# A change to a kernel

A Trainium2 kernel in raw Bass. Each change is traced through the code before it is run; then its result is given, and at the end why.

## The inputs

The reference program's inputs, by name, type and shape:

~~~text
x: float32 [4, 512, 512]
ctx_2048: float32 [4, 64, 512]
mask_BxS2_ik0: int32 [4, 64]
g_xattn: float32 [1]
g_ffn: float32 [1]
L0_xattn_Wq: float32 [512, 512]
L0_xattn_bq: float32 [512]
L0_xattn_Wk: float32 [512, 512]
L0_xattn_bk: float32 [512]
L0_xattn_Wv: float32 [512, 512]
L0_xattn_bv: float32 [512]
L0_xattn_Wo: float32 [512, 512]
L0_xattn_bo: float32 [512]
L0_xattn_ln_gamma: float32 [512]
L0_xattn_ln_beta: float32 [512]
L0_xattn_residual_scale: float32 []
L0_ffn_gate_weight: float32 [8, 512]
L0_ffn_gate_up_proj: float32 [8, 2048, 512]
L0_ffn_down_proj: float32 [8, 512, 1024]
~~~

## The kernel

This version passes the check below. Parts that the changes do not touch are left out, as marked.

~~~python
import concourse.bass as bass
from concourse import mybir
from contextlib import ExitStack
ALU = mybir.AluOpType
ACT = mybir.ActivationFunctionType
AX = mybir.AxisListType
# ... lines 7 to 12 stand in the diff
NB = 4
S = 512
TT = S // P
NT = NB * TT
TOK = NB * S
T = 64
CT = (NB + 1) * T
NH, HD = 16, 32
PAIRS = NH // 2
E = 8
I = 1024
TOPK = 2
GU = 4
DH = 2
PW = 4 * 512
IC = I // P
MAXT = TOK * TOPK // P + E - 1
SLOTT = MAXT + 1
EPS = 1e-5
# ... lines 32 to 37 stand in the diff
        def sb(name, shape, dt=F32, scope=st):
            return scope.enter_context(nc.sbuf_tensor(name, shape, dt))
# ... lines 40 to 47 stand in the diff
        logits = sb("logits", [P, NT, E])
        gate_w = sb("gate_w", [P, KC, E])
# ... lines 50 to 66 stand in the diff
        wkv_hi = sb("wkv_hi", [P, 2, KC, H], F32R, kvw)
        wkv_lo = sb("wkv_lo", [P, 2, KC, H], F32R, kvw)
        kvw.close()
        xt_hi = sb("xt_hi", [P, KC, S], F32R, pa)
        xt_lo = sb("xt_lo", [P, KC, S], F32R, pa)
        q_hi = sb("q_hi", [P, KC, S], F32R, pa)
        q_lo = sb("q_lo", [P, KC, S], F32R, pa)
# ... lines 74 to 78 left out
        ex_hi = sb("ex_hi", [P, 2, S], F32R, pa)
        ex_lo = sb("ex_lo", [P, 2, S], F32R, pa)
# ... lines 81 to 83 left out
        kbd_hi = sb("kbd_hi", [P, KC, P], F32R, pa)
# ... lines 85 to 96 left out
        o_n = sb("o_n", [P, 2, S], F32, pa)
# ... lines 98 to 116 left out
        pe_ = ExitStack()
        raw = sb("raw", [P, GU + DH, PW], F32, pe_)
        g_hi = sb("g_hi", [P, GU, KC, 512], F32R, pe_)
# ... lines 120 to 126 stand in the diff
        hid = sb("hid", [P, GU, 256], F32, pe_)
        hd_hi = sb("hd_hi", [P, IC, P], F32R, pe_)
        hd_lo = sb("hd_lo", [P, IC, P], F32R, pe_)
        y_sb = sb("y_sb", [P, H], F32, pe_)
# ... lines 131 to 175 stand in the diff
        pe_.close()
        def f32(ap):
            return ap.bitcast(F32)
        wload = [sem(f"attn_weights{w}_loaded") for w in range(4)]
        cload, xload, rload, crload, setup = (sem(n) for n in
            ("constants_loaded", "x_loaded", "residual_loaded", "context_loaded", "pool_setup"))
        gates_ready, w_hi_done, w_lo_done = sem("gates_ready"), sem("attn_w_hi"), sem("attn_w_lo")
        dset = sem("vector_setup")
        ln_bias, ln_stats, ln_mean, ln_var, ln_rstd, hs_done = (sem(n) for n in
            ("ln_bias", "ln_stats", "ln_mean", "ln_var", "ln_rstd", "hs_done"))
        xt_tr, xt_h, xt_l = sem("xt_transposed"), sem("xt_hi_done"), sem("xt_lo_done")
        c_h, c_l, kv_mm, kv_sb, k_h, k_l, v_h, v_l = (sem(n) for n in
            ("context_hi", "context_lo", "kv_product", "kv_biased", "k_hi_placed", "k_lo_placed",
             "v_hi_placed", "v_lo_placed"))
        q_mm, q_h, q_l = sem("q_product"), sem("q_hi_done"), sem("q_lo_done")
        s_mm, s_clip, s_exp, e_h, e_l = (sem(n) for n in
            ("scores_product", "scores_clipped", "exp_done", "exp_hi_done", "exp_lo_done"))
        pair_mm, o_ev, den_c, den_r, r_h, r_l, r_mm, o_nd, o_h, o_l = (sem(n) for n in
            ("pair_product", "context_copied", "sums_copied", "sums_inverted", "inverse_hi", "inverse_lo",
             "inverse_spread", "context_normalised", "o_hi_done", "o_lo_done"))
        d_mm, d_ready, dstats, dmean, dvar, drstd, dgam, xb_done, x1_done = (sem(n) for n in
            ("delta_product", "delta_scaled", "delta_stats", "delta_mean", "delta_var", "delta_rstd",
             "delta_gamma", "x_with_beta", "x1_done"))
        hstats, hmean, hvar, hrstd, h_done = (sem(n) for n in ("h_stats", "h_mean", "h_var", "h_rstd", "h_done"))
# ... lines 200 to 205 stand in the diff
        idx_0, idx_g, idx_s, gath, scat = (sem(n) for n in ("first_index", "gather_index", "scatter_index", "rows_gathered", "rows_scattered"))
        gt_tr, gt_h, gt_l = sem("slot_rows_transposed"), sem("slot_rows_hi"), sem("slot_rows_lo")
        gu_mm, silu_done, hid_done, hd_tr, hd_h, hd_l = (sem(n) for n in
            ("gate_up_product", "silu_done", "hidden_done", "hidden_transposed", "hidden_hi", "hidden_lo"))
        y_mm, y_ready, y_free = sem("down_product"), sem("y_ready"), sem("y_added")
        block = st.enter_context(nc.Block())
        def product3(eng, psum, a_hi, a_lo, b_hi, b_lo, n=KC, first=True, last=True):
            for k in range(n):
                for j, (a, b) in enumerate(((a_hi, b_hi), (a_hi, b_lo), (a_lo, b_hi))):
                    mm = eng.matmul(psum, a(k), b(k), start=(first and k == 0 and j == 0),
                                    stop=(last and k == n - 1 and j == 2))
            return mm
# ... lines 218 to 223 left out
        def _(sp):
            sp.sem_inc(x1_store, 16 * TT)
            sp.sem_inc(h_store, 16 * TT)
            sp.dma_start(c_raw[:, :, :], ctx_t).then_inc(crload, 16)
            for w in range(2):
                sp.dma_start(raw[:, w, :], w_attn[w]).then_inc(wload[w], 16)
            sp.dma_start(xs[:, :, :], x_b[0]).then_inc(xload, 16)
            for w in range(2, 4):
                sp.dma_start(raw[:, w, :], w_attn[w]).then_inc(wload[w], 16)
            sp.wait_ge(w_lo_done, 4)
            def stores(n):
                for t in range(TT):
                    sp.wait_ge(x1_done, n * TT + t + 1)
                    sp.dma_start(out_rows[n * TT + t], xr[:, t, :]).then_inc(x1_store, 16)
                    sp.wait_ge(h_done, n * TT + t + 1)
                    sp.dma_start(h_rows[n * TT + t], dh[:, t, :]).then_inc(h_store, 16)
            def batch(b, back, front):
                if front:
                    sp.wait_ge(hs_done, b * TT + TT)
                    sp.dma_start(xs[:, :, :], x_b[b + 1]).then_inc(xload, 16)
                if back:
                    stores(b - 1)
                sp.wait_ge(x1_store, (b + 1) * 16 * TT)
                sp.dma_start(xr[:, :, :], x_b[b]).then_inc(rload, 16)
            batch(0, False, True)
# ... lines 249 to 260 stand in the diff
                    sp.dma_start(raw[:, p, :], w_exp[e, p]).then_inc(raw_in[p], 16)
                for p in range(DH):
                    sp.wait_ge(dn_split, (e - 1) * DH + p + 1)
                    sp.dma_start(raw[:, GU + p, :], w_exp[e, GU + p]).then_inc(raw_in[GU + p], 16)
        @block.gpsimd
        def _(pool):
            pool.memset(ident[:, :], 0.0).then_inc(setup, 1)
            pool.wait_ge(setup, 1)
            pool.affine_select(out=ident[:, :], in_=ident[:, :], compare_op=ALU.not_equal, fill=1.0,
                               base=0, pattern=[[-1, P]], channel_multiplier=1).then_inc(setup, 1)
            pool.memset(mhalf[:, :], -0.5).then_inc(setup, 1)
            for tile in (kbd_hi, kbd_lo, vbd_hi, vbd_lo, hsel):
# ... lines 273 to 277 left out
            pool.affine_select(out=bsel[:, :, :, :], in_=rden[:, :].rearrange("p (m a d) -> p m a d", m=KC, a=4),
                               compare_op=ALU.is_equal,
                               fill=0.0, base=0, pattern=[[-4, KC], [-1, 4], [0, HD]],
# ... lines 281 to 286 stand in the diff
                pool.wait_ge(ln_rstd, n + 1)
                pool.tensor_tensor(nm_a[:, :], mn_a[:, :], rs_a[:, :], ALU.mult).then_inc(ln_bias, 1)
            def o_low(n, m):
                pool.wait_ge(o_h, n * KC + m + 1)
                pool.tensor_tensor(o_lo[:, m, :], o_n[:, m % 2, :], f32(o_hi[:, m, :]), ALU.subtract).then_inc(o_l, 1)
            def add_beta(n, t):
                pool.wait_ge(rload, (n + 1) * 16)
                pool.tensor_tensor(xr[:, t, :], xr[:, t, :], rows[:, 3, :], ALU.add).then_inc(xb_done, 1)
# ... lines 295 to 300 left out
            def batch(b, back, front):
                for s in range(PAIRS + 1):
                    if s < PAIRS:
                        pool.wait_ge(e_h, b * PAIRS + s + 1)
                        pool.tensor_tensor(ex_lo[:, s % 2, :], ex[:, s % 2, :], f32(ex_hi[:, s % 2, :]),
                                           ALU.subtract).then_inc(e_l, 1)
                    if s == 0 and back:
                        for m in range(KC):
                            o_low(b - 1, m)
# ... lines 310 to 314 left out
                        ln_inverse(b + 1)
                    if s in (1, 2) and back:
                        add_beta(b - 1, 2 * s - 2)
# ... lines 318 to 330 stand in the diff
                if t < TT:
# ... lines 332 to 359 stand in the diff
                                        in_offset=bass.IndirectOffsetOnAxis(ap=g_idx[:, 0:1], axis=0)
                                        ).then_inc(gath, 16)
            pool.tensor_copy(g_idx[:, :], slot_idx[:, 0:1]).then_inc(idx_0, 1)
            pool.wait_ge(idx_0, 1)
            gather()
            with pool.Fori(0, used) as g:
# ... lines 366 to 371 stand in the diff
                gather()
                plain(pool)
                pool.wait_ge(y_ready, g + 2)
                pool.tensor_copy(s_idx[:, :], slot_idx[:, bass.ds(g, 1)]).then_inc(idx_s, 1)
                plain(pool)
                pool.wait_ge(idx_s, g + 1)
                pool.indirect_dma_start(out=out[:, :],
                                        out_offset=bass.IndirectOffsetOnAxis(ap=s_idx[:, 0:1], axis=0),
                                        in_=y_sb[:, :], in_offset=None,
                                        compute_op=ALU.add).then_inc(scat, 16)
                pool.wait_ge(scat, g * 16 + 16)
                pool.sem_inc(y_free, 1)
# ... lines 384 to 386 left out
        def _(dve):
            dve.sem_inc(hd_l, 2)
            dve.sem_inc(lg_done, TT)
# ... lines 390 to 392 left out
            def split_weight(w):
                hi, lo = (a[:, w % 2, :, :].rearrange("p k n -> p (k n)")
# ... lines 395 to 443 left out
            def normalise(n, m):
                dve.wait_ge(r_mm, n * KC + m + 1)
                dve.wait_ge(o_ev, n * KC + m + 1)
                if m >= 2:
                    dve.wait_ge(o_l, n * KC + m - 1)
                dve.tensor_tensor(o_n[:, m % 2, :], bank[3 - m % 2][:, :], o_un[:, m, :], ALU.mult).then_inc(o_nd, 1)
# ... lines 450 to 532 left out
            for h in range(2):
                dve.tensor_tensor(k_all[:, 2 * h:2 * h + 2, :], bank[6 + h][:, :].rearrange("p (k t) -> p k t", k=2),
                                  bcol[:, 1, 2 * h:2 * h + 2].unsqueeze(2).to_broadcast([P, 2, NB * T]),
                                  ALU.add).then_inc(kv_sb, 1)
            split_weight(2)
            dve.wait_ge(kv_mm, 2)
            for place in range(NB + 1):
                dve.tensor_tensor(v_all[:, place, :], bank[2 + (place - 1) % NB][:, :], rows[:, 0, :],
                                  ALU.add).then_inc(kv_sb, 1)
# ... lines 542 to 546 left out
            q_low(0, 1)
            split_weight(3)
            batch(0, False, True)
# ... lines 550 to 557 stand in the diff
                if 1 <= t <= TT:
                    residual(NB - 1, t - 1)
                if t >= 2:
# ... lines 561 to 566 stand in the diff
                ins.then_inc(rt, 1)
# ... lines 568 to 601 stand in the diff
            link(dve.tensor_tensor(trm[:, :, :], tri[:, :, :],
# ... lines 603 to 633 stand in the diff
            link(dve.tensor_tensor(tabf[:, 0:SLOTT - 1, 1], tabf[:, 1:SLOTT, 0], tabf[:, 0:SLOTT - 1, 0], ALU.subtract))
            link(dve.tensor_copy(tabf[:, 1:SLOTT, 2], tabf[:, 0:SLOTT - 1, 1]))
# ... lines 636 to 658 stand in the diff
                last = dve.value_load(tile_tab[0:1, bass.ds(g, 1), 1:2].rearrange("p a b -> p (a b)"), min_val=0, max_val=1)
                first = dve.value_load(tile_tab[0:1, bass.ds(g, 1), 2:3].rearrange("p a b -> p (a b)"), min_val=0, max_val=1)
                def hidden_lo(p):
                    dve.wait_ge(hd_h, g * GU + p + 1)
                    dve.tensor_tensor(hd_lo[:, 2 * p:2 * p + 2, :].rearrange("p k n -> p (k n)"),
                                      bank[4 + p % 2][:, 0:256],
                                      f32(hd_hi[:, 2 * p:2 * p + 2, :].rearrange("p k n -> p (k n)")),
                                      ALU.subtract).then_inc(hd_l, 1)
                for p in range(GU):
                    dve.wait_ge(silu_done, g * GU + p + 1)
                    dve.tensor_tensor(hid[:, p, :], silu[:, p, :], bank[p][:, 256:512], ALU.mult).then_inc(hid_done, 1)
                    if p >= 1:
                        hidden_lo(p - 1)
                    with dve.If(last):
                        dve.wait_ge(gu_hi, expert * GU + GU + p + 1)
                        split_lo(g_lo[:, p, :, :], g_hi[:, p, :, :], p, gu_split)
                    if p < DH:
                        with dve.If(first):
                            dve.wait_ge(dn_h, expert * DH + p + 1)
# ... lines 678 to 683 left out
        def _(act):
# ... lines 685 to 692 left out
            def split_weight(w):
                act.wait_ge(wload[w], 16)
                hi = (wkv_hi if w < 2 else w_hi)[:, w % 2, :, :].rearrange("p k n -> p (k n)")
# ... lines 696 to 722 left out
            def h_copy(n, t):
                act.wait_ge(h_tr, n * TT + t + 1)
                act.activation(ht[:, t % 2, :, :].rearrange("p k n -> p (k n)"), bank[t % 2][:, :],
                               ACT.Copy).then_inc(h_ev, 1)
            def batch(b, back, front):
                for s in range(PAIRS + 1):
# ... lines 729 to 750 left out
                    if s == PAIRS and front:
                        act.wait_ge(s_mm, b * PAIRS + PAIRS)
                        k_high(b + 1)
                    if s >= 5 and back:
                        h_copy(b - 1, s - 5)
                    if s >= 2 and s % 2 == 0:
                        act.wait_ge(pair_mm, b * PAIRS + s)
                        if s == PAIRS:
                            act.activation(den[:, :], bank[7][0:NH, :], ACT.Copy, scale=1.0 + 1e-8).then_inc(den_c, 1)
                        act.activation(o_un[:, s // 2 - 1, :], bank[6][:, :], ACT.Copy).then_inc(o_ev, 1)
                    if s == PAIRS and front:
# ... lines 762 to 764 left out
            act.wait_ge(cload, 80)
            act.activation(tg[:, 0:2], gsc[:, 0:2], ACT.Tanh).then_inc(gates_ready, 1)
            normalise_x(0)
# ... lines 768 to 774 stand in the diff
            q_high(0, 0)
            q_high(0, 1)
            split_weight(3)
            batch(0, False, True)
            with act.Fori(1, NB - 1) as b:
                batch(b, True, True)
# ... lines 781 to 803 stand in the diff
                                   bank[4 + p % 2][:, 0:256], ACT.Copy).then_inc(hd_h, 1)
                for p in range(GU):
                    act.wait_ge(gu_mm, g * GU + p + 1)
# ... lines 807 to 809 left out
                    with act.If(last):
                        act.wait_ge(raw_in[p], expert * 16 + 32)
                        split_hi(g_hi[:, p, :, :], p, gu_hi)
                    if p < DH:
                        with act.If(first):
                            act.wait_ge(raw_in[GU + p], expert * 16 + 16)
                            split_hi(dn_hi[:, p, :, :], GU + p, dn_h)
                hidden_hi(GU - 1)
                act.wait_ge(gt_tr, g + 2)
# ... lines 819 to 825 stand in the diff
            pe.wait_ge(setup, 12)
            def x_transposes(n, b):
                pe.wait_ge(hs_done, n * TT + TT)
                if b is not None:
                    pe.wait_ge(lg_done, b * TT)
# ... lines 831 to 851 left out
            def pv(b, s, back):
# ... lines 853 to 860 left out
                product3(pe, bank[6][:, :],
                         lambda k: vbd_hi[:, m, j, :, :].rearrange("p a d -> p (a d)"),
                         lambda k: vbd_lo[:, m, j, :, :].rearrange("p a d -> p (a d)"),
                         lambda k: ex_hi[:, j, :], lambda k: ex_lo[:, j, :], n=1, first=(j == 0), last=(j == 1))
                at = NH - 2 - 2 * s
                for a, e_ in enumerate((ex_hi, ex_lo)):
                    mm = pe.matmul(bank[7][:, :], hsel[:, at:at + P], e_[:, j, :],
                                   start=(s == 0 and a == 0), stop=(s == PAIRS - 1 and a == 1))
                mm.then_inc(pair_mm, 1)
            def spread(n, m):
                if m == 0:
                    pe.wait_ge(r_l, n + 1)
                if m >= 2:
                    pe.wait_ge(o_nd, n * KC + m - 1)
                for a, r_ in enumerate((r_hi, r_lo)):
# ... lines 876 to 889 stand in the diff
                    pe.wait_ge(lg_done, n * TT + TT + t - 1)
                for k in range(KC):
                    tr = pe.transpose(bank[t % 2][:, k * P:(k + 1) * P], dh[:, t, k * P:(k + 1) * P], ident[:, :])
                tr.then_inc(h_tr, 1)
            def router(n, t):
                pe.wait_ge(h_ev, n * TT + t + 1)
                for k in range(KC):
                    mm = pe.matmul(bank[t % 2][:, 0:E], ht[:, t % 2, k, :], gate_w[:, k, :],
                                   start=(k == 0), stop=(k == KC - 1))
                mm.then_inc(lg_mm, 1)
            def batch(b, back, front):
                for s in range(PAIRS + 1):
                    if s < PAIRS:
# ... lines 903 to 942 left out
            for m in range(KC):
                mm = product3(pe, bank[6 + m // 2][:, (m % 2) * NB * T:(m % 2 + 1) * NB * T],
                              lambda k: wkv_hi[:, 0, k, m * P:(m + 1) * P], lambda k: wkv_lo[:, 0, k, m * P:(m + 1) * P],
                              lambda k: c_hi[:, k, 0:NB * T], lambda k: c_lo[:, k, 0:NB * T])
            mm.then_inc(kv_mm, 1)
            pe.wait_ge(w_lo_done, 2)
            for n in range(NB):
                two = slice(n * T, n * T + 2 * T)
                mm = product3(pe, bank[2 + n][:, :], lambda k: c_hi[:, k, two], lambda k: c_lo[:, k, two],
                              lambda k: wkv_hi[:, 1, k, :], lambda k: wkv_lo[:, 1, k, :])
            mm.then_inc(kv_mm, 1)
# ... lines 954 to 960 left out
                batch(b, True, True)
            batch(NB - 1, True, False)
# ... lines 963 to 989 stand in the diff
                for k in range(KC):
                    tr = pe.transpose(bank[6][:, k * P:(k + 1) * P], xg[:, k * P:(k + 1) * P], ident[:, :])
                tr.then_inc(gt_tr, 1)
            slot_rows(0)
            used = pe.value_load(n_tiles[0:1, 0:1], min_val=1, max_val=MAXT)
            with pe.Fori(0, used) as g:
                expert = pe.value_load(tile_tab[0:1, bass.ds(g, 1), 0:1].rearrange("p a b -> p (a b)"), min_val=0, max_val=E - 1)
                def hidden_t(p):
                    pe.wait_ge(hid_done, g * GU + p + 1)
                    pe.wait_ge(hd_l, g * GU + p + 1)
# ... lines 1000 to 1002 left out
                def down(c):
                    if c % 2 == 0:
                        pe.wait_ge(hd_l, g * GU + c // 2 + 3)
                    if c % 4 == 0:
                        pe.wait_ge(dn_split, expert * DH + c // 4 + 1)
                    if c == 0:
                        pe.wait_ge(y_ready, g + 1)
                    mm = product3(pe, bank[7][:, :], lambda k: hd_hi[:, c, :], lambda k: hd_lo[:, c, :],
                                  lambda k: dn_hi[:, c // 4, c % 4, :], lambda k: dn_lo[:, c // 4, c % 4, :],
                                  n=1, first=(c == 0), last=(c == IC - 1))
                    if c == IC - 1:
                        mm.then_inc(y_mm, 1)
                pe.wait_ge(gt_l, g + 1)
                for p in range(GU):
                    pe.wait_ge(gu_split, expert * GU + p + 1)
                    product3(pe, bank[p][:, :], lambda k: gt_hi[:, k, :], lambda k: gt_lo[:, k, :],
                             lambda k: g_hi[:, p, k, :], lambda k: g_lo[:, p, k, :]).then_inc(gu_mm, 1)
# ... lines 1020 to 1023 left out
                hidden_t(GU - 1)
                down(2)
                down(3)
# ... lines 1027 to 1033 stand in the diff
    import numpy as np
    import concourse.bacc as bacc
    from concourse.bass_utils import run_bass_kernel_spmd
# ... lines 1037 to 1042 left out
    w_attn = np.stack([by_rows(w).reshape(P, KC * H) for w in (L0_xattn_Wk, L0_xattn_Wv, L0_xattn_Wq, L0_xattn_Wo)])
# ... lines 1044 to 1049 left out
    w_exp = np.concatenate([gu.reshape(E, GU, P, PW), dn.reshape(E, DH, P, PW)], axis=1)
# ... lines 1051 to 1061 left out
~~~

## The check

Each version is built for the chip and then run in the instruction-level simulator with its race detector on. The run must end, and the outputs must be finite and agree with the reference within bounds. A version can fail by a data race, a semaphore race, a deadlock, NaN or inf, wrong values, a read of memory that it has not written, or a refusal by the build. The simulator fills memory that was never written with NaN and refuses most reads of bytes that still belong to an earlier tile. The race detector takes semaphore waits and drains, with what follows from them, as order. Queue order serves between TensorE's matmuls and transposes, except in the row-tile case below; on another engine it does not order a compute instruction's write after an earlier compute instruction's read, whatever the distance. It also counts as data races, when nothing orders them, two engines on one PSUM bank and 32-partition quadrant, reads included; two matmuls from different row tiles of one tiling mode into one bank and quadrant; and two Pool instructions in which different Q7 cores both read or both write the same 16 partitions, the cores being counted from each operand's start partition. A wait on an engine's compute instruction covers its earlier compute instructions. Most reads of SBUF or PSUM bytes last written under another tensor's name are refused, padding included.

## Change 1, to the kernel above

~~~diff
--- before.py
+++ after.py
@@ -7,6 +7,7 @@
 F32 = mybir.dt.float32
 F32R = mybir.dt.float32r
 I32 = mybir.dt.int32
+F16 = mybir.dt.float16
 P = 128
 H = 512
 KC = H // P
@@ -32,6 +33,7 @@
 INV_SCALE = float(HD) ** -0.5
 CLIP = 50.0 / INV_SCALE
 NEG_BIG = -3.0e38
+HW = H + E
 def flamingo_gated_block(nc, x, ctx_t, mask, w_attn, b_cols, b_rows, gates, gate_t, w_exp, out):
     st = ExitStack()
     with st:
@@ -40,8 +42,10 @@
         def sem(name):
             return st.enter_context(nc.semaphore(name))
         bank = [st.enter_context(nc.psum_tensor(f"bank{i}", [P, 512], F32)) for i in range(8)]
-        h_dram = nc.dram_tensor("h_rows", [TOK + P, H], F32).ap()
-        h_rows = h_dram.rearrange("(n p) d -> n p d", p=P)
+        h_dram = nc.dram_tensor("h_rows", [TOK + P, HW], F32).ap()
+        h_rows = h_dram.rearrange("(n p) d -> n p d", p=P)[:, :, 0:H]
+        h_cw = h_dram.rearrange("(n p) d -> p n d", p=P)[:, 0:NT, H:HW]
+        pad_cw = h_dram.rearrange("(n p) d -> n p d", p=P)[NT][:, H:HW]
         out_rows = out.rearrange("(n p) d -> n p d", p=P)
         x_b = x.rearrange("(b t p) d -> b p t d", p=P, t=TT)
         ident = sb("ident", [P, P])
@@ -50,17 +54,27 @@
         gsc = sb("gsc", [P, 3])
         tg = sb("tg", [P, 3])
         slot_idx = sb("slot_idx", [P, SLOTT], I32)
-        slot_w = sb("slot_w", [P, SLOTT])
+        w_cur = sb("w_cur", [P, 1])
         tile_tab = sb("tile_tab", [P, SLOTT, 4], I32)
         n_tiles = sb("n_tiles", [P, 4], I32)
+        iota_e = sb("iota_e", [P, NT, E])
+        iota_e2 = sb("iota_e2", [P, NT, E])
+        iota_n = sb("iota_n", [P, E, 16])
+        iota_tile = sb("iota_tile", [P, SLOTT])
+        iota_p = sb("iota_p", [P, P])
+        tok1 = sb("tok1", [P, NT])
+        pidx = sb("pidx", [P, 1])
+        tri = sb("tri", [P, E, E])
+        upper = sb("upper", [P, P], F16)
+        ones = sb("ones", [P, P], F16)
         pa = ExitStack()
+        o_un = sb("o_un", [P, KC, S], F32, pa)
+        sc = sb("sc", [P, 2, S], F32, pa)
+        ex = sb("ex", [P, 2, S], F32, pa)
         o_hi = sb("o_hi", [P, KC, S], F32R, pa)
         o_lo = sb("o_lo", [P, KC, S], F32R, pa)
         dh = sb("dh", [P, TT, H], F32, pa)
         xr = sb("xr", [P, TT, H], F32, pa)
-        o_un = sb("o_un", [P, KC, S], F32, pa)
-        sc = sb("sc", [P, 2, S], F32, pa)
-        ex = sb("ex", [P, 2, S], F32, pa)
         w_hi = sb("w_hi", [P, 2, KC, H], F32R, pa)
         w_lo = sb("w_lo", [P, 2, KC, H], F32R, pa)
         kvw = ExitStack()
@@ -120,7 +134,7 @@
         g_lo = sb("g_lo", [P, GU, KC, 512], F32R, pe_)
         dn_hi = sb("dn_hi", [P, DH, 4, H], F32R, pe_)
         dn_lo = sb("dn_lo", [P, DH, 4, H], F32R, pe_)
-        xg = sb("xg", [P, H], F32, pe_)
+        xg = sb("xg", [P, HW], F32, pe_)
         gt_hi = sb("gt_hi", [P, KC, P], F32R, pe_)
         gt_lo = sb("gt_lo", [P, KC, P], F32R, pe_)
         silu = sb("silu", [P, GU, 256], F32, pe_)
@@ -131,45 +145,36 @@
         g_idx = sb("g_idx", [P, 1], I32, pe_)
         s_idx = sb("s_idx", [P, 1], I32, pe_)
         pr = ExitStack()
-        NE3 = [P, NT, E]
-        iota_e = sb("iota_e", NE3, F32, pr)
+        NE3, NE4, OH4 = [P, NT, E], [P, TOPK, NT, E], [P, TOPK, NT, SLOTT]
         eq = sb("eq", NE3, F32, pr)
-        oh1 = sb("oh1", NE3, F32, pr)
-        oh2 = sb("oh2", NE3, F32, pr)
-        sel = sb("sel", NE3, F32, pr)
+        tmp3 = sb("tmp3", NE3, F32, pr)
         lg2 = sb("lg2", NE3, F32, pr)
-        posn = sb("posn", NE3, F32, pr)
-        tmp3 = sb("tmp3", NE3, F32, pr)
+        oh = sb("oh", NE4, F32, pr)
+        sel = sb("sel", [P, NT + 1, E], F16, pr)
+        cw = sb("cw", NE3, F32, pr)
         m1 = sb("m1", [P, NT, 1], F32, pr)
         m2 = sb("m2", [P, NT, 1], F32, pr)
         i1 = sb("i1", [P, NT, 1], F32, pr)
         wk = sb("wk", [P, TOPK, NT], F32, pr)
         wden = sb("wden", [P, NT], F32, pr)
-        slot = sb("slot", [P, TOPK, NT], F32, pr)
-        slot_i = sb("slot_i", [P, TOPK, NT], I32, pr)
-        sa_i = sb("sa_i", [P, TOPK, NT], I32, pr)
-        sb_i = sb("sb_i", [P, TOPK, NT], I32, pr)
-        sa = sb("sa", [P, TOPK, NT], F32, pr)
-        sbp = sb("sbp", [P, TOPK, NT], F32, pr)
-        tok1 = sb("tok1", [P, NT], F32, pr)
-        iota40 = sb("iota40", [P, SLOTT], F32, pr)
-        iota128 = sb("iota128", [P, P], F32, pr)
-        pidx = sb("pidx", [P, 1], F32, pr)
-        upper = sb("upper", [P, P], F32, pr)
-        ones = sb("ones", [P, P], F32, pr)
-        iota_n = sb("iota_n", [P, E, 16], F32, pr)
+        prod = sb("prod", NE4, F32, pr)
+        rank = sb("rank", [P, TOPK, NT], F32, pr)
+        rank_i = sb("rank_i", [P, TOPK, NT], I32, pr)
+        tile_i = sb("tile_i", [P, TOPK, NT], I32, pr)
+        place_i = sb("place_i", [P, TOPK, NT], I32, pr)
+        tile_f = sb("tile_f", [P, TOPK, NT], F32, pr)
+        place_f = sb("place_f", [P, TOPK, NT], F32, pr)
+        base_f = sb("base_f", [P, TOPK, NT], F32, pr)
         cmp_n = sb("cmp_n", [P, E, 16], F32, pr)
-        nexp = sb("nexp", [P, E], F32, pr)
         tl = sb("tl", [P, E, 1], F32, pr)
-        tri = sb("tri", [P, E, E], F32, pr)
         trm = sb("trm", [P, E, E], F32, pr)
         tend = sb("tend", [P, E, 1], F32, pr)
         base = sb("base", [P, E], F32, pr)
         ind = sb("ind", [P, E, SLOTT], F32, pr)
         tabf = sb("tabf", [P, SLOTT, 4], F32, pr)
-        ohb = sb("ohb", [P, NT, P], F32, pr)
-        oha = sb("oha", [P, TOPK, NT, 2, SLOTT], F32, pr)
-        ohe = sb("ohe", [P, NT, SLOTT], F32, pr)
+        oh_place = sb("oh_place", [P, TOPK, NT, P], F16, pr)
+        oh_tile = sb("oh_tile", OH4, F16, pr)
+        tok_tile = sb("tok_tile", OH4, F16, pr)
         tv = sb("tv", [P, SLOTT], F32, pr)
         tz = sb("tz", [P, SLOTT], F32, pr)
         pr.close()
@@ -200,6 +205,7 @@
         h_tr, h_ev, lg_mm, lg_done = (sem(n) for n in ("h_transposed", "h_evacuated", "logits_product", "logits_done"))
         x1_store, h_store, pad_store = sem("x1_stored"), sem("h_stored"), sem("pad_rows_stored")
         rt, rt_pool, rt_act, rt_pe = (sem(n) for n in ("routing_vector", "routing_pool", "routing_act", "routing_product"))
+        cw_store, w_next = sem("combine_weights_stored"), sem("slot_weights_copied")
         tables = sem("tables_ready")
         raw_in = [sem(f"raw_piece{p}_loaded") for p in range(GU + DH)]
         gu_hi, gu_split, dn_h, dn_split = (sem(n) for n in ("gu_hi_done", "gu_split_done", "down_hi_done", "down_split_done"))
@@ -249,12 +255,21 @@
             with sp.Fori(1, NB - 1) as b:
                 batch(b, True, True)
             batch(NB - 1, True, False)
+            sp.wait_ge(o_nd, NT)
+            sp.wait_ge(e_l, NB * PAIRS)
+            for p in range(2):
+                sp.dma_start(raw[:, p, :], w_exp[0, p]).then_inc(raw_in[p], 16)
+            sp.wait_ge(d_mm, NT)
+            for p in range(2, GU):
+                sp.dma_start(raw[:, p, :], w_exp[0, p]).then_inc(raw_in[p], 16)
             stores(NB - 1)
             sp.wait_ge(x1_store, 16 * (NT + TT))
             sp.wait_ge(h_store, 16 * (NT + TT))
             sp.wait_ge(lg_done, TT + NT)
-            for p in range(GU + DH):
+            for p in range(GU, GU + DH):
                 sp.dma_start(raw[:, p, :], w_exp[0, p]).then_inc(raw_in[p], 16)
+            sp.wait_ge(rt, cw_step[0])
+            sp.dma_start(h_cw, cw[:, :, :]).then_inc(cw_store, 16)
             with sp.Fori(1, E) as e:
                 for p in range(GU):
                     sp.wait_ge(gu_split, (e - 1) * GU + p + 1)
@@ -281,6 +296,7 @@
                                channel_multiplier=1).then_inc(setup, 1)
             pool.dma_start(out_rows[NT], f32(kbd_hi[:, :, :]).rearrange("p k n -> p (k n)")).then_inc(pad_store, 16)
             pool.dma_start(h_rows[NT], f32(kbd_hi[:, :, :]).rearrange("p k n -> p (k n)")).then_inc(pad_store, 16)
+            pool.dma_start(pad_cw, f32(kbd_hi[:, 0, 0:E])).then_inc(pad_store, 16)
             def ln_inverse(n):
                 pool.wait_ge(ln_var, n + 1)
                 pool.tensor_tensor(rs_a[:, :], ve_a[:, :], mhalf[:, :], ALU.pow).then_inc(ln_rstd, 1)
@@ -318,13 +334,29 @@
                         add_beta(b - 1, 2 * s - 1)
             pool.wait_ge(setup, 12)
             ln_inverse(0)
+            def pattern(ap, pat, base_, cm):
+                pool.iota(ap, pattern=pat, base=base_, channel_multiplier=cm,
+                          allow_small_or_imprecise_dtypes=True).then_inc(rt_pool, 1)
+            pattern(iota_e[:, :, :], [[0, NT], [1, E]], -E, 0)
+            pattern(iota_e2[:, :, :], [[0, NT], [1, E]], -2 * E, 0)
+            pattern(iota_n[:, :, :], [[0, E], [P, 16]], 0, 0)
+            pattern(iota_tile[:, :], [[1, SLOTT]], 0, 0)
+            pattern(iota_p[:, :], [[1, P]], 0, 0)
+            pattern(tok1[:, :], [[P, NT]], 1, 1)
+            pattern(pidx[:, :], [[0, 1]], TOK + 1, 1)
+            pool.memset(upper[:, :], 1.0).then_inc(rt_pool, 1)
+            pool.memset(ones[:, :], 1.0).then_inc(rt_pool, 1)
+            pool.memset(tri[:, :, :], 1.0).then_inc(rt_pool, 1)
+            pool.wait_ge(rt_pool, 10)
+            pool.affine_select(out=upper[:, :], in_=upper[:, :], compare_op=ALU.is_gt, fill=0.0,
+                               base=0, pattern=[[1, P]], channel_multiplier=-1).then_inc(rt_pool, 1)
+            pool.affine_select(out=tri[:, :, :], in_=tri[:, :, :], compare_op=ALU.is_ge, fill=0.0,
+                               base=0, pattern=[[1, E], [-1, E]], channel_multiplier=0).then_inc(rt_pool, 1)
             pool.wait_ge(dset, 5)
             batch(0, False, True)
             with pool.Fori(1, NB - 1) as b:
                 batch(b, True, True)
             batch(NB - 1, True, False)
-            for m in range(KC):
-                o_low(NB - 1, m)
             for t in range(TT):
                 add_beta(NB - 1, t)
             for t in range(TT + 1):
@@ -332,28 +364,10 @@
                     inverse_delta(NB - 1, t)
                 if t >= 1:
                     inverse_h(NB - 1, t - 1)
-            pool.wait_ge(lg_done, TT + NT)
-            pool.wait_ge(h_store, 16 * (NT + TT))
-            def pattern(ap, pat, base_, cm):
-                pool.iota(ap, pattern=pat, base=base_, channel_multiplier=cm,
-                          allow_small_or_imprecise_dtypes=True).then_inc(rt_pool, 1)
-            pattern(iota_e[:, :, :], [[0, NT], [1, E]], -E, 0)
-            pool.memset(upper[:, :], 1.0).then_inc(rt_pool, 1)
-            pool.memset(ones[:, :], 1.0).then_inc(rt_pool, 1)
-            pool.memset(tri[:, :, :], 1.0).then_inc(rt_pool, 1)
-            pool.wait_ge(rt_pool, 4)
-            pool.affine_select(out=upper[:, :], in_=upper[:, :], compare_op=ALU.is_gt, fill=0.0,
-                               base=0, pattern=[[1, P]], channel_multiplier=-1).then_inc(rt_pool, 1)
-            pool.affine_select(out=tri[:, :, :], in_=tri[:, :, :], compare_op=ALU.is_ge, fill=0.0,
-                               base=0, pattern=[[1, E], [-1, E]], channel_multiplier=0).then_inc(rt_pool, 1)
-            pattern(iota_n[:, :, :], [[0, E], [P, 16]], 0, 0)
-            pattern(iota40[:, :], [[1, SLOTT]], 0, 0)
-            pattern(iota128[:, :], [[1, P]], 0, 0)
-            pattern(tok1[:, :], [[P, NT]], 1, 1)
-            pattern(pidx[:, :], [[0, 1]], TOK + 1, 1)
             pool.wait_ge(tables, 1)
             pool.wait_ge(h_store, 16 * (NT + TT))
-            pool.wait_ge(pad_store, 32)
+            pool.wait_ge(cw_store, 16)
+            pool.wait_ge(pad_store, 48)
             used = pool.value_load(n_tiles[0:1, 0:1], min_val=1, max_val=MAXT)
             def gather():
                 pool.indirect_dma_start(out=xg[:, :], out_offset=None, in_=h_dram[:, :],
@@ -366,6 +380,7 @@
                 pool.wait_ge(gath, g * 16 + 16)
                 plain(pool)
                 pool.wait_ge(gt_tr, g + 1)
+                pool.wait_ge(w_next, g + 1)
                 pool.tensor_copy(g_idx[:, :], slot_idx[:, bass.ds(g + 1, 1)]).then_inc(idx_g, 1)
                 plain(pool)
                 pool.wait_ge(idx_g, g + 1)
@@ -550,8 +565,12 @@
             with dve.Fori(1, NB - 1) as b:
                 batch(b, True, True)
             batch(NB - 1, True, False)
+            normalise(NB - 1, 0)
             for m in range(KC):
-                normalise(NB - 1, m)
+                if m < KC - 1:
+                    normalise(NB - 1, m + 1)
+                dve.wait_ge(o_h, (NB - 1) * KC + m + 1)
+                dve.tensor_tensor(o_lo[:, m, :], o_n[:, m % 2, :], f32(o_hi[:, m, :]), ALU.subtract).then_inc(o_l, 1)
             for t in range(TT + 2):
                 if t < TT:
                     update(NB - 1, t)
@@ -561,6 +580,12 @@
                     normalised(NB - 1, t - 2)
             for t in range(TT):
                 keep_logits(NB - 1, t)
+            def split_lo(dst, hi, p, done):
+                dve.tensor_tensor(dst.rearrange("p k n -> p (k n)"), raw[:, p, :],
+                                  f32(hi.rearrange("p k n -> p (k n)")), ALU.subtract).then_inc(done, 1)
+            def first_gu(p):
+                dve.wait_ge(gu_hi, p + 1)
+                split_lo(g_lo[:, p, :, :], g_hi[:, p, :, :], p, gu_split)
             step = [0]
             def link(ins):
                 step[0] += 1
@@ -568,34 +593,41 @@
                 dve.wait_ge(rt, step[0])
             def bc(ap):
                 return ap.to_broadcast(NE3)
-            dve.wait_ge(rt_pool, 11)
-            dve.wait_ge(h_store, 16 * (NT + TT))
+            dve.wait_ge(rt_pool, 12)
             dve.wait_ge(lg_done, TT + NT)
-            link(dve.tensor_reduce(m1[:, :, 0], logits[:, :, :], AX.X, ALU.max))
-            def choose(oh, lg, m):
+            def choose(c, lg, m):
+                link(dve.tensor_reduce(m[:, :, 0], lg, AX.X, ALU.max))
                 link(dve.tensor_tensor(eq[:, :, :], lg, bc(m[:, :, :]), ALU.is_equal))
                 link(dve.scalar_tensor_tensor(out=tmp3[:, :, :], in0=eq[:, :, :], scalar=-float(E),
                                               in1=iota_e[:, :, :], op0=ALU.mult, op1=ALU.add))
                 link(dve.tensor_reduce(i1[:, :, 0], tmp3[:, :, :], AX.X, ALU.min))
-                link(dve.tensor_scalar(tmp3[:, :, :], iota_e[:, :, :], -float(E), None, ALU.add))
-                link(dve.tensor_tensor(oh, tmp3[:, :, :], bc(i1[:, :, :]), ALU.is_equal))
-            choose(oh1[:, :, :], logits[:, :, :], m1)
-            link(dve.scalar_tensor_tensor(out=lg2[:, :, :], in0=oh1[:, :, :], scalar=NEG_BIG,
+                link(dve.tensor_tensor(oh[:, c, :, :], iota_e2[:, :, :], bc(i1[:, :, :]), ALU.is_equal))
+            choose(0, logits[:, :, :], m1)
+            link(dve.scalar_tensor_tensor(out=lg2[:, :, :], in0=oh[:, 0, :, :], scalar=NEG_BIG,
                                           in1=logits[:, :, :], op0=ALU.mult, op1=ALU.add))
-            link(dve.tensor_reduce(m2[:, :, 0], lg2[:, :, :], AX.X, ALU.max))
-            choose(oh2[:, :, :], lg2[:, :, :], m2)
-            link(dve.tensor_tensor(sel[:, :, :], oh1[:, :, :], oh2[:, :, :], ALU.add))
-            sel_step[0] = step[0]
+            choose(1, lg2[:, :, :], m2)
             link(dve.tensor_tensor(wk[:, 1, :], m2[:, :, 0], m1[:, :, 0], ALU.subtract))
             diff_step[0] = step[0]
+            dve.memset(sel[:, NT, :], 0.0)
+            link(dve.tensor_tensor(sel[:, 0:NT, :], oh[:, 0, :, :], oh[:, 1, :, :], ALU.add))
+            sel_step[0] = step[0]
             dve.wait_ge(rt_act, 1)
             link(dve.tensor_scalar(wden[:, :], wk[:, 1, :], 1.0, None, ALU.add))
             link(dve.reciprocal(wk[:, 0, :], wden[:, :]))
             link(dve.tensor_scalar(wk[:, 0, :], wk[:, 0, :], tg[:, 1:2], None, ALU.mult))
             link(dve.tensor_tensor(wk[:, 1, :], wk[:, 1, :], wk[:, 0, :], ALU.mult))
+            link(dve.tensor_tensor(prod[:, :, :, :], oh[:, :, :, :], wk[:, :, :].unsqueeze(3).to_broadcast(NE4), ALU.mult))
+            link(dve.tensor_tensor(cw[:, :, :], prod[:, 0, :, :], prod[:, 1, :, :], ALU.add))
+            cw_step[0] = step[0]
             dve.wait_ge(rt_pe, 1)
-            link(dve.tensor_copy(nexp[:, :], bank[1][:, 0:E]))
-            link(dve.tensor_tensor(cmp_n[:, :, :], nexp[:, :].unsqueeze(2).to_broadcast([P, E, 16]),
+            link(dve.tensor_tensor(prod[:, :, :, :], oh[:, :, :, :],
+                                   bank[0][:, 0:NT * E].rearrange("p (t e) -> p t e", e=E).unsqueeze(1).to_broadcast(NE4),
+                                   ALU.mult))
+            link(dve.tensor_reduce(rank[:, :, :], prod[:, :, :, :], AX.X, ALU.add))
+            link(dve.tensor_copy(rank_i[:, :, :], rank[:, :, :]))
+            link(dve.tensor_scalar(place_i[:, :, :], rank_i[:, :, :], P - 1, None, ALU.bitwise_and))
+            link(dve.tensor_copy(place_f[:, :, :], place_i[:, :, :]))
+            link(dve.tensor_tensor(cmp_n[:, :, :], bank[0][:, NT * E:(NT + 1) * E].unsqueeze(2).to_broadcast([P, E, 16]),
                                    iota_n[:, :, :], ALU.is_gt))
             link(dve.tensor_reduce(tl[:, :, 0], cmp_n[:, :, :], AX.X, ALU.add))
             link(dve.tensor_scalar(tl[:, :, 0], tl[:, :, 0], 1.0, None, ALU.max))
@@ -603,31 +635,21 @@
                                    tl[:, :, 0].unsqueeze(1).to_broadcast([P, E, E]), ALU.mult))
             link(dve.tensor_reduce(tend[:, :, 0], trm[:, :, :], AX.X, ALU.add))
             link(dve.tensor_tensor(base[:, :], tend[:, :, 0], tl[:, :, 0], ALU.subtract))
-            link(dve.tensor_scalar(base[:, :], base[:, :], float(P), None, ALU.mult))
-            link(dve.tensor_tensor(posn[:, :, :], bank[0][:, 0:NT * E].rearrange("p (t e) -> p t e", e=E),
-                                   base[:, :].unsqueeze(1).to_broadcast(NE3), ALU.add))
-            for c, oh in enumerate((oh1, oh2)):
-                link(dve.tensor_tensor(tmp3[:, :, :], posn[:, :, :], oh[:, :, :], ALU.mult))
-                link(dve.tensor_reduce(slot[:, c, :], tmp3[:, :, :], AX.X, ALU.add))
-            link(dve.tensor_copy(slot_i[:, :, :], slot[:, :, :]))
-            link(dve.tensor_scalar(sa_i[:, :, :], slot_i[:, :, :], 7, None, ALU.logical_shift_right))
-            link(dve.tensor_scalar(sb_i[:, :, :], slot_i[:, :, :], P - 1, None, ALU.bitwise_and))
-            link(dve.tensor_copy(sa[:, :, :], sa_i[:, :, :]))
-            link(dve.tensor_copy(sbp[:, :, :], sb_i[:, :, :]))
+            link(dve.tensor_tensor(prod[:, :, :, :], oh[:, :, :, :],
+                                   base[:, :].unsqueeze(1).unsqueeze(1).to_broadcast(NE4), ALU.mult))
+            link(dve.tensor_reduce(base_f[:, :, :], prod[:, :, :, :], AX.X, ALU.add))
+            link(dve.tensor_scalar(tile_i[:, :, :], rank_i[:, :, :], 7, None, ALU.logical_shift_right))
+            link(dve.tensor_copy(tile_f[:, :, :], tile_i[:, :, :]))
+            link(dve.tensor_tensor(tile_f[:, :, :], tile_f[:, :, :], base_f[:, :, :], ALU.add))
             for c in range(TOPK):
-                link(dve.tensor_tensor(ohe[:, :, :], iota40[:, :].unsqueeze(1).to_broadcast([P, NT, SLOTT]),
-                                       sa[:, c, :].unsqueeze(2).to_broadcast([P, NT, SLOTT]), ALU.is_equal))
-                link(dve.tensor_tensor(oha[:, c, :, 0, :], ohe[:, :, :],
+                link(dve.tensor_tensor(oh_tile[:, c, :, :], iota_tile[:, :].unsqueeze(1).to_broadcast([P, NT, SLOTT]),
+                                       tile_f[:, c, :].unsqueeze(2).to_broadcast([P, NT, SLOTT]), ALU.is_equal))
+                link(dve.tensor_tensor(tok_tile[:, c, :, :], oh_tile[:, c, :, :],
                                        tok1[:, :].unsqueeze(2).to_broadcast([P, NT, SLOTT]), ALU.mult))
-                link(dve.tensor_tensor(oha[:, c, :, 1, :], ohe[:, :, :],
-                                       wk[:, c, :].unsqueeze(2).to_broadcast([P, NT, SLOTT]), ALU.mult))
-            for c in range(TOPK):
-                if c:
-                    dve.wait_ge(rt_pe, 1 + c)
-                link(dve.tensor_tensor(ohb[:, :, :], iota128[:, :].unsqueeze(1).to_broadcast([P, NT, P]),
-                                       sbp[:, c, :].unsqueeze(2).to_broadcast([P, NT, P]), ALU.is_equal))
-                ohb_step[c] = step[0]
-            link(dve.tensor_tensor(ind[:, :, :], iota40[:, :].unsqueeze(1).to_broadcast([P, E, SLOTT]),
+                link(dve.tensor_tensor(oh_place[:, c, :, :], iota_p[:, :].unsqueeze(1).to_broadcast([P, NT, P]),
+                                       place_f[:, c, :].unsqueeze(2).to_broadcast([P, NT, P]), ALU.is_equal))
+                token_step[c] = step[0]
+            link(dve.tensor_tensor(ind[:, :, :], iota_tile[:, :].unsqueeze(1).to_broadcast([P, E, SLOTT]),
                                    tend[:, :, :].to_broadcast([P, E, SLOTT]), ALU.is_ge))
             link(dve.tensor_reduce(tabf[:, :, 0], ind[:, 0:E - 1, :].rearrange("p e n -> p n e"), AX.X, ALU.add))
             link(dve.memset(tabf[:, :, 1:4], 0.0))
@@ -636,23 +658,20 @@
             link(dve.memset(tabf[:, 0:1, 2:3], 1.0))
             link(dve.tensor_copy(tile_tab[:, :, :], tabf[:, :, :]))
             link(dve.tensor_copy(n_tiles[:, 0:1], tend[:, E - 1, :]))
-            dve.wait_ge(rt_pe, 1 + TOPK)
-            link(dve.tensor_copy(slot_w[:, :], bank[2][:, SLOTT:2 * SLOTT]))
+            first_gu(0)
+            dve.wait_ge(rt_pe, 2)
             link(dve.tensor_copy(tv[:, :], bank[2][:, 0:SLOTT]))
             link(dve.tensor_scalar(tz[:, :], tv[:, :], 0.0, pidx[:, 0:1], ALU.is_equal, ALU.mult))
             link(dve.scalar_tensor_tensor(out=tz[:, :], in0=tv[:, :], scalar=-1.0, in1=tz[:, :],
                                           op0=ALU.add, op1=ALU.add))
             link(dve.tensor_copy(slot_idx[:, :], tz[:, :]))
             dve.sem_inc(tables, 1)
-            def split_lo(dst, hi, p, done):
-                dve.tensor_tensor(dst.rearrange("p k n -> p (k n)"), raw[:, p, :],
-                                  f32(hi.rearrange("p k n -> p (k n)")), ALU.subtract).then_inc(done, 1)
-            for p in range(GU):
-                dve.wait_ge(gu_hi, p + 1)
-                split_lo(g_lo[:, p, :, :], g_hi[:, p, :, :], p, gu_split)
+            first_gu(1)
+            first_gu(2)
             dve.wait_ge(gt_h, 1)
             dve.tensor_tensor(gt_lo[:, :, :].rearrange("p k n -> p (k n)"), bank[6][:, :],
                               f32(gt_hi[:, :, :].rearrange("p k n -> p (k n)")), ALU.subtract).then_inc(gt_l, 1)
+            first_gu(3)
             used = dve.value_load(n_tiles[0:1, 0:1], min_val=1, max_val=MAXT)
             with dve.Fori(0, used) as g:
                 expert = dve.value_load(tile_tab[0:1, bass.ds(g, 1), 0:1].rearrange("p a b -> p (a b)"), min_val=0, max_val=E - 1)
@@ -768,7 +787,7 @@
             split_weight(2)
             x_high(0)
             act.wait_ge(setup, 12)
-            act.wait_ge(pad_store, 32)
+            act.wait_ge(pad_store, 48)
             act.wait_ge(kv_sb, 3 + NB)
             k_high(0)
             v_high(0)
@@ -781,23 +800,32 @@
             batch(NB - 1, True, False)
             for m in range(KC):
                 o_high(NB - 1, m)
-            for t in range(TT):
-                h_copy(NB - 1, t)
+            def split_hi(dst, p, done):
+                act.activation(dst.rearrange("p k n -> p (k n)"), raw[:, p, :], ACT.Copy).then_inc(done, 1)
+            def first_gu(p):
+                act.wait_ge(raw_in[p], 16)
+                split_hi(g_hi[:, p, :, :], p, gu_hi)
+            act.wait_ge(d_mm, NT)
+            first_gu(0)
+            h_copy(NB - 1, 0)
+            first_gu(1)
+            h_copy(NB - 1, 1)
+            h_copy(NB - 1, 2)
+            h_copy(NB - 1, 3)
+            first_gu(2)
             act.wait_ge(rt, diff_step[0])
             act.activation(wk[:, 1, :], wk[:, 1, :], ACT.Exp).then_inc(rt_act, 1)
+            first_gu(3)
             act.wait_ge(tables, 1)
-            def split_hi(dst, p, done):
-                act.activation(dst.rearrange("p k n -> p (k n)"), raw[:, p, :], ACT.Copy).then_inc(done, 1)
-            for p in range(GU):
-                act.wait_ge(raw_in[p], 16)
-                split_hi(g_hi[:, p, :, :], p, gu_hi)
             act.wait_ge(gt_tr, 1)
             act.activation(gt_hi[:, :, :].rearrange("p k n -> p (k n)"), bank[6][:, :], ACT.Copy).then_inc(gt_h, 1)
+            act.activation(w_cur[:, :], xg[:, H:H + 1], ACT.Copy).then_inc(w_next, 1)
             used = act.value_load(n_tiles[0:1, 0:1], min_val=1, max_val=MAXT)
             with act.Fori(0, used) as g:
                 expert = act.value_load(tile_tab[0:1, bass.ds(g, 1), 0:1].rearrange("p a b -> p (a b)"), min_val=0, max_val=E - 1)
                 last = act.value_load(tile_tab[0:1, bass.ds(g, 1), 1:2].rearrange("p a b -> p (a b)"), min_val=0, max_val=1)
                 first = act.value_load(tile_tab[0:1, bass.ds(g, 1), 2:3].rearrange("p a b -> p (a b)"), min_val=0, max_val=1)
+                expert_next = act.value_load(tile_tab[0:1, bass.ds(g + 1, 1), 0:1].rearrange("p a b -> p (a b)"), min_val=0, max_val=E - 1)
                 def hidden_hi(p):
                     act.wait_ge(hd_tr, g * GU + p + 1)
                     act.activation(hd_hi[:, 2 * p:2 * p + 2, :].rearrange("p k n -> p (k n)"),
@@ -819,7 +847,10 @@
                 act.activation(gt_hi[:, :, :].rearrange("p k n -> p (k n)"), bank[6][:, :], ACT.Copy).then_inc(gt_h, 1)
                 act.wait_ge(y_mm, g + 1)
                 act.wait_ge(y_free, g + 1)
-                act.activation(y_sb[:, :], bank[7][:, :], ACT.Copy, scale=slot_w[:, bass.ds(g, 1)]).then_inc(y_ready, 1)
+                act.wait_ge(w_next, g + 1)
+                act.activation(y_sb[:, :], bank[7][:, :], ACT.Copy, scale=w_cur[:, 0:1]).then_inc(y_ready, 1)
+                act.wait_ge(y_ready, g + 2)
+                act.activation(w_cur[:, :], xg[:, bass.ds(expert_next + H, 1)], ACT.Copy).then_inc(w_next, 1)
         @block.tensor
         def _(pe):
             pe.sem_inc(y_ready, 1)
@@ -876,14 +907,21 @@
                     mm = pe.matmul(bank[3 - m % 2][:, :], bsel[:, m, :, :].rearrange("p a d -> p (a d)"), r_[:, :],
                                    start=(a == 0), stop=(a == 1))
                 mm.then_inc(r_mm, 1)
-            def o_product(n, t):
-                if t == 0:
+            def o_product(n, t, by_chunk=False):
+                if t == 0 and not by_chunk:
                     pe.wait_ge(o_l, n * KC + KC)
                 if t >= 2:
                     pe.wait_ge(d_ready, n * TT + t - 1)
-                product3(pe, bank[2 + t % 2][:, :],
-                         lambda k: o_hi[:, k, t * P:(t + 1) * P], lambda k: o_lo[:, k, t * P:(t + 1) * P],
-                         lambda k: w_hi[:, 1, k, :], lambda k: w_lo[:, 1, k, :]).then_inc(d_mm, 1)
+                if by_chunk:
+                    pe.wait_ge(o_nd, n * KC + KC)
+                for k in range(KC):
+                    if by_chunk:
+                        pe.wait_ge(o_l, n * KC + k + 1)
+                    mm = product3(pe, bank[2 + t % 2][:, :],
+                                  lambda _: o_hi[:, k, t * P:(t + 1) * P], lambda _: o_lo[:, k, t * P:(t + 1) * P],
+                                  lambda _: w_hi[:, 1, k, :], lambda _: w_lo[:, 1, k, :],
+                                  n=1, first=(k == 0), last=(k == KC - 1))
+                mm.then_inc(d_mm, 1)
             def h_transposes(n, t):
                 pe.wait_ge(h_done, n * TT + t + 1)
                 if t >= 2:
@@ -963,27 +1001,27 @@
             for m in range(KC):
                 spread(NB - 1, m)
             for t in range(TT):
-                o_product(NB - 1, t)
+                o_product(NB - 1, t, by_chunk=(t == 0))
             for t in range(TT):
                 h_transposes(NB - 1, t)
-                router(NB - 1, t)
-            pe.wait_ge(rt_pool, 11)
+                if t >= 1:
+                    router(NB - 1, t - 1)
+            router(NB - 1, TT - 1)
+            pe.wait_ge(rt_pool, 12)
             pe.wait_ge(rt, sel_step[0])
             selv = sel[:, :, :].rearrange("p t e -> p (t e)")
-            pe.matmul(bank[0][:, 0:NT * E], upper[:, :], selv, start=True, stop=False, skip_group_check=True)
-            for s in range(1, NT):
-                pe.matmul(bank[0][:, s * E:NT * E], ones[:, :], selv[:, 0:(NT - s) * E],
-                          start=False, stop=(s == NT - 1), skip_group_check=True)
-            for t in range(NT):
-                mm = pe.matmul(bank[1][:, 0:E], ones[:, :], selv[:, t * E:(t + 1) * E], start=(t == 0), stop=(t == NT - 1))
+            width = (NT + 1) * E
+            pe.matmul(bank[0][:, 0:width], upper[:, :], selv, start=True, stop=False, skip_group_check=True)
+            for s in range(1, NT + 1):
+                mm = pe.matmul(bank[0][:, s * E:width], ones[:, :], selv[:, 0:width - s * E],
+                               start=False, stop=(s == NT), skip_group_check=True)
             mm.then_inc(rt_pe, 1)
             for c in range(TOPK):
-                pe.wait_ge(rt, ohb_step[c])
+                pe.wait_ge(rt, token_step[c])
                 for t in range(NT):
-                    mm = pe.matmul(bank[2][:, 0:2 * SLOTT], ohb[:, t, :],
-                                   oha[:, c, t, :, :].rearrange("p a n -> p (a n)"),
+                    mm = pe.matmul(bank[2][:, 0:SLOTT], oh_place[:, c, t, :], tok_tile[:, c, t, :],
                                    start=(c == 0 and t == 0), stop=(c == TOPK - 1 and t == NT - 1))
-                mm.then_inc(rt_pe, 1)
+            mm.then_inc(rt_pe, 1)
             pe.wait_ge(tables, 1)
             def slot_rows(n):
                 pe.wait_ge(gath, n * 16 + 16)
@@ -1027,7 +1065,7 @@
                 slot_rows(g + 1)
                 for c in range(4, IC):
                     down(c)
-sel_step, diff_step, ohb_step = [0], [0], [0, 0]
+sel_step, diff_step, cw_step, token_step = [0], [0], [0], [0, 0]
 def kernel(x, ctx_2048, mask_BxS2_ik0, g_xattn, g_ffn, L0_xattn_Wq, L0_xattn_bq, L0_xattn_Wk, L0_xattn_bk,
            L0_xattn_Wv, L0_xattn_bv, L0_xattn_Wo, L0_xattn_bo, L0_xattn_ln_gamma, L0_xattn_ln_beta,
            L0_xattn_residual_scale, L0_ffn_gate_weight, L0_ffn_gate_up_proj, L0_ffn_down_proj):
~~~

### Trace

1. The diff, in order.
 - Constants: F16 and HW = 520 are added.
 - DRAM: `h_rows` widens to 520 columns; `h_cw` and `pad_cw` view the last 8.
 - Persistent SBUF: `slot_w` becomes `w_cur`; iota tables, `tri`, `upper`, `ones` leave `pr`. `o_un`, `sc`, `ex` move to the front of `pa`.
 - `xg` widens; `pr` is rewritten (`oh`, `cw`, `prod`, `oh_place`, `tok_tile`, F16 `sel`).
 - Semaphores `cw_store` and `w_next` are added.
 - SP: expert pieces 0 to 3 load earlier; `cw` is stored after `sp.wait_ge(rt, cw_step[0])`.
 - Pool: pad weights, early patterns, the last `o_low` moved to DVE, waits on `cw_store` and `w_next`.
 - DVE: `o_lo`, routing and `first_gu`.
 - ACT: `first_gu` and the `w_cur` copies.
 - PE: `by_chunk`, skewed router, prefix product in bank 0, token product in bank 2.
 - Module level: `cw_step` and `token_step`.

2. Overlay of `raw` on `pa`. `o_un` takes 4*512*4 = 8192 bytes, `sc` and `ex` 4096 each, and `o_hi`, `o_lo`, `dh`, `xr` 8192 each. If the scopes start at one base, as their order suggests, raw[0] = `o_un`, raw[1] = `sc`+`ex`, raw[2] = `o_hi`, raw[3] = `o_lo`, raw[4] = `dh`, raw[5] = `xr`. Is a piece loaded too early? Raw[0] waits `o_nd` ≥ 16, which is NB*KC, so the last `normalise` has read `o_un`. Raw[1] waits `e_l` ≥ 32, the last Pool read of `ex`. Raw[2] and raw[3] wait `d_mm` ≥ 16, the last PE read of `o_hi` and `o_lo`. Raw[4] and raw[5] follow the store counts and `lg_done`. The loads close.

3. Overlay of `g_hi` and `g_lo`. `g_hi` is 32 KiB at offset 48 KiB, over `w_hi` and `w_lo`; ACT writes it after `act.wait_ge(d_mm, NT)`. `g_lo` covers `xt_*` and `q_*`, whose PE reads precede the last `d_mm`, and DVE is past `lg_done`. At the start, raw[1] holds Wv while DVE will later write `sc`: DVE waits `kv_mm` ≥ 2 and PE waited `w_lo_done` ≥ 2, so that read is finished.

4. Last batch `o_lo`. DVE writes chunk m after `o_h` 12+m+1. `normalise(3, m+1)` is issued before it and for m+1 ≥ 2 waits `o_l` ≥ 12+m, which chunk m-1 has posted. With m = 1, normalise 2 waits `o_l` 14 - 1 = 13, posted by chunk 0. There is no circle here. PE waits `o_l` 13 to 16 chunk by chunk, and `o_nd` 16 before its first write to bank 2, which normalise reads.

5. Router skew. `h_transposes(3, t)` then `router(3, t-1)` use opposite banks t%2. For t = 2 the transposes wait `lg_done` 12+4+1 = 17, made by `keep_logits` of t = 0, whose router has been issued. The cycle does not exist.

6. Prefix in bank 0. Width is 17*8 = 136 columns, and sixteen ones-products shift by s*8. Column block 16 collects all 16 tiles plus a zeroed block, the expert totals. Only the first matmul has `start`, so the bank accumulates as the Trainium skill's PSUM page describes. F16 holds 0 and 1 exactly, and token numbers up to 2048 exactly. DVE reads bank 0 as its only PSUM input after `rt_pe` 1.

7. Weight hand-over. ACT copies `xg[:, H:H+1]` after `gt_tr` 1, `w_next` = 1. Pool at trip 0 waits `w_next` 1 before gathering again. At trip g ACT waits `y_ready` g+2 before overwriting `w_cur`; PE's initial increment makes that count right. `expert_next` at g+1 ≤ 39 stays inside SLOTT = 40. This closes.

8. The combine-weight store. The lines are `sp.wait_ge(rt, cw_step[0])` and `sp.dma_start(h_cw, cw[:, :, :])`. `cw_step[0] = step[0]` is assigned inside the DVE body. Is the number known when the SP body is traced? The body order in the file is SP, `@block.gpsimd`, DVE, ACT, `@block.tensor`. The other step lists are read only in ACT (`diff_step`) and PE (`sel_step`, `token_step`), both after DVE. Pool, which precedes DVE, uses the fixed `tables` count instead. SP also precedes DVE, so on a first trace in file order it reads the initial `cw_step = [0]`. The wait becomes `rt` ≥ 0, which is always true.

9. Consequence of step 8. SP's last effective wait is `lg_done` 20 (TT + NT = 4 + 16), and it then issues raw[4], raw[5] and the `cw` store. DVE starts routing at the same `lg_done` count. Before `cw` it runs two five-link `choose` calls, `lg2`, a subtraction, `sel`, a wait for ACT's Exp, four weight operations and `prod`: about 20 serial links. The store therefore reads `cw` before any instruction has written it under that name. The bytes are either never written or left by a `pa` tensor: `cw` sits about 171 KiB past the `pa` base, and the omitted `pa` lines hide which. The simulator refuses stale bytes in most reads, where they were last written under another tensor's name. Were the read allowed, the later DVE write of `cw` would be unordered with it, a data race second in line. Pool's `cw_store` ≥ 16 wait shields only the DRAM side.

10. Weighing. The overlays, the router skew and the `w_cur` exchange close on printed waits. The `cw` store does not: its wait value is read before the DVE body sets it. The forecast is a failure on the store's read of unwritten or stale `cw` bytes, with the unordered read and write as the nearest alternative. The remaining doubt is whether the bodies are traced in file order, which the printed lines suggest but do not state.

Verdict before the run: it reads memory that it has not written, or goes out of bounds (chance of passing: 17 in 100).

### Result

The version failed with a data race.

~~~text
RaceCondition: Single-core race (core 0)
WRITE(cw) without proper synchronization with prior op READ(cw) that updates combine_weights_stored to 16, but this WRITE only waited on combine_weights_stored >= 0. The prior op is SDMA packets on HWDGE queue of SP (qSPDynamicHW) engines 0,1,2,3,4,5,6,7,8,9,10,11,12,13,14,15 (#51 on engine 0).
Prior Instruction I-201 :  SP DMACopy wait:S[routing_vector]>=0 out=[dt.float32@h_rows_set+512:[[520, 128], [66560, 16], [1, 8]]] in=[dt.float32@cw_set:[[128, 128], [8, 16], [1, 8]]] queue=qSPDynamicHW mode=Copy oob_is_err=True cce_op=AluOpType.bypass single_packet=False ant_dge_precooked=True  update:S[combine_weights_stored]+=16
Current Instruction I-1358 : DVE TensorTensor wait:S[routing_vector]>=18 out=[dt.float32@cw_set:[[128, 128], [1, 128]]] in=[dt.float32@prod_set:[[256, 128], [1, 128]], dt.float32@prod_set+128:[[256, 128], [1, 128]]] op=AluOpType.add  update:S[routing_vector]++1
~~~

## Trying a fix

Step 8 names the fault: SP is traced before the DVE body sets `cw_step[0]`. The message confirms it: I-201 waits `routing_vector` >= 0, while I-1358 still waits for 18, so `cw` is complete only at 19. A wait value independent of trace order would repair it.

~~~diff
--- before.py
+++ after.py
@@ -207,4 +207,5 @@
         rt, rt_pool, rt_act, rt_pe = (sem(n) for n in ("routing_vector", "routing_pool", "routing_act", "routing_product"))
         cw_store, w_next = sem("combine_weights_stored"), sem("slot_weights_copied")
+        cw_ready = sem("combine_weights_ready")
         tables = sem("tables_ready")
         raw_in = [sem(f"raw_piece{p}_loaded") for p in range(GU + DH)]
@@ -269,5 +270,5 @@
             for p in range(GU, GU + DH):
                 sp.dma_start(raw[:, p, :], w_exp[0, p]).then_inc(raw_in[p], 16)
-            sp.wait_ge(rt, cw_step[0])
+            sp.wait_ge(cw_ready, 1)
             sp.dma_start(h_cw, cw[:, :, :]).then_inc(cw_store, 16)
             with sp.Fori(1, E) as e:
@@ -619,5 +620,5 @@
             link(dve.tensor_tensor(prod[:, :, :, :], oh[:, :, :, :], wk[:, :, :].unsqueeze(3).to_broadcast(NE4), ALU.mult))
             link(dve.tensor_tensor(cw[:, :, :], prod[:, 0, :, :], prod[:, 1, :, :], ALU.add))
-            cw_step[0] = step[0]
+            dve.sem_inc(cw_ready, 1)
             dve.wait_ge(rt_pe, 1)
             link(dve.tensor_tensor(prod[:, :, :, :], oh[:, :, :, :],
@@ -1066,5 +1067,5 @@
                 for c in range(4, IC):
                     down(c)
-sel_step, diff_step, cw_step, token_step = [0], [0], [0], [0, 0]
+sel_step, diff_step, token_step = [0], [0], [0, 0]
 def kernel(x, ctx_2048, mask_BxS2_ik0, g_xattn, g_ffn, L0_xattn_Wq, L0_xattn_bq, L0_xattn_Wk, L0_xattn_bk,
            L0_xattn_Wv, L0_xattn_bv, L0_xattn_Wo, L0_xattn_bo, L0_xattn_ln_gamma, L0_xattn_ln_beta,
~~~

`link` makes DVE wait for the `cw` add before `dve.sem_inc(cw_ready, 1)`, so SP's store follows the write, as `tables` does for its readers. No deadlock appears: DVE needs Pool, ACT's Exp and pieces 0 to 3 at most, all issued before this wait. `cw` is written once. One more semaphore is taken. The remaining risk is a later fault in the new hand-over of weights or the reordered splits, which the race hid. Chance of passing: 77 in 100.

The patched version passed the check.

The run confirms the cure and shows no second fault; the patched version was not run on a chip. `dve.sem_inc(cw_ready, 1)` stands where `link` already waits, so DVE gains no wait, and SP waits for no more than the `cw` write that its store needs. The price is one semaphore. The early loads and the combine-weight store are kept. The other step lists are filled before ACT and PE read them, so they need no mending.

## Why change 1 failed

The rule is that a wait whose number comes from a Python list holds the number its Python expression had when the line was traced; a later assignment in another body does not change it. It comes from the code, and the message bears it out. Before the change the weights stayed in `slot_w` and no SP line read a routing result, so no step number was needed in a body traced before DVE.

The place of the increment matters, since the Trainium skill's PSUM page says that one on a sequencer instruction alone does not signal completion; here the wait in `link` supplies it.

A chip would be harmed too. The architecture page calls unsynchronised access to the same memory a real hazard, and here the early store would likely put stale weights into `h_rows`, later copied to `w_cur` (not run).

The trace in hindsight. Step 8 found the cause. The ranking in steps 9 and 10 failed: "The simulator refuses stale bytes" was set first and the data race "second in line". No printed line established which `pa` tensor, if any, had written those bytes under another name, and step 9 itself said the omitted lines hide it. The race needed nothing hidden once step 8 was granted: no DVE routing line up to the `cw` write waits on `cw_store` or on anything that follows it, so the SP read and the DVE write were unordered whatever the bytes held. It should have ranked above the uncertain fault. The message shows the race; why the read itself was not refused is not shown.

Step 9's 171 KiB recounts correctly before padding, provided that `pe_` starts at the `pa` base, which the printed lines suggest but do not show.

To carry over. When a wait's number comes from a Python list filled while another engine's body is built, check that the filling body stands before the reading one. If it does not, take the initial value as the wait. If no other wait orders the two accesses, rank that unordered pair above a fault that depends on what left-out lines put in the bytes.
